# A change to a kernel

A Trainium2 kernel in raw Bass for eight cores. Each change is traced through the code before it is run; then its result is given, and at the end why.

## The inputs

The reference program's inputs, by name, type and shape, before any split over the cores:

~~~text
x: float32 [16, 1024, 256]
adj: float32 [16, 1024, 1024]
nodemask: int32 [16, 1024]
L0_gnn_W: float32 [256, 256]
L0_gnn_a1: float32 [256]
L0_gnn_a2: float32 [256]
L0_gnn_g1: float32 [1024]
L0_gnn_b1: float32 [1024]
L0_gnn_g2: float32 [1024]
L0_gnn_b2: float32 [1024]
L0_gnn_g3: float32 [256]
L0_gnn_b3: float32 [256]
L1_gnn_eps: float32 [1]
L1_gnn_W1: float32 [256, 512]
L1_gnn_b1: float32 [512]
L1_gnn_W2: float32 [512, 256]
L1_gnn_b2: float32 [256]
L2_gnn_W: float32 [256, 256]
L3_gnn_weight: float32 [256, 256]
L3_gnn_bias: float32 [256]
~~~

## The kernel

This version passes the check below. Parts that the changes do not touch are left out, as marked.

~~~python
import math
from contextlib import ExitStack
import concourse.bass as bass
from concourse import mybir
ACT = mybir.ActivationFunctionType
ALU = mybir.AluOpType
F32 = mybir.dt.float32
F16 = mybir.dt.float16
BF16 = mybir.dt.bfloat16
I32 = mybir.dt.int32
AX = mybir.AxisListType.X
P = 128
CORES = 8
# ... lines 14 to 21 left out
        self.B, self.N, self.D = x.shape
        self.H = w1.shape[1]
        self.T = self.N // P
# ... lines 25 to 52 left out
def nodes_block(nc, S, x, wt, w, a12, keep, wh_dram, wh_stored):
    B, N, D, T, KD = S.B, S.N, S.D, S.T, S.KD
# ... lines 55 to 58 left out
    with ExitStack() as ctx:
        sb = lambda name, shape, dt: ctx.enter_context(nc.sbuf_tensor(name, shape, dt))
        ps = lambda name, shape, dt: ctx.enter_context(nc.psum_tensor(name, shape, dt))
        sem = lambda name: ctx.enter_context(nc.semaphore(name))
# ... lines 63 to 91 left out
        h_ready, h_turned, hth_ready, htl_ready = sem("a_h_ready"), sem("a_h_turned"), sem("a_hth_ready"), sem("a_htl_ready")
# ... lines 93 to 97 left out
        nodes = lambda k: slice(k * N // 2, (k + 1) * N // 2)
# ... lines 99 to 104 left out
        def _(e):
# ... lines 106 to 113 left out
            for i in range(-2, B):
                if i + 2 + XS < B:
                    e.wait_ge(h_ready, (i + 3) * T)
# ... lines 117 to 122 left out
        def _(e):
# ... lines 124 to 132 left out
            for b in range(B):
                e.wait_ge(ln_var, b + 1)
                after(e, h_ready, (b - 1) * T)
                e.tensor_tensor(rstd[:, b % 2, :], ve[:], keep["minus_half"][:, 0:T], ALU.pow).then_inc(ln_rstd, 1)
        @block.vector
        def _(e):
            def shifts(b):
                e.wait_ge(ln_rstd, b + 1)
                after(e, h_ready, (b - 1) * T)
# ... lines 142 to 150 left out
            def wh_low(b, g):
# ... lines 152 to 155 left out
                parts, whole = tiles_of(whs, b, g, True)
                e.tensor_tensor(parts[:, :, 1, :], whole, parts[:, :, 0, :], ALU.subtract).then_inc(low_done, 1)
# ... lines 158 to 178 left out
            for c, col in enumerate((keep["ecol"], keep["fcol"])):
                e.tensor_tensor(col[:].rearrange("p t b -> p b t"), ef_ps[:, :, :, c], ef_low[:, :, :, c], ALU.add)
        @block.scalar
        def _(e):
            def h_values(b, tiles):
# ... lines 184 to 186 left out
                for t in tiles:
                    e.activation(h[:, t, :], xin[b % XS][:, t, :], ACT.Relu, bias=shift[:, b % 2, t:t + 1],
                                 scale=rstd[:, b % 2, t:t + 1]).then_inc(h_ready, 1)
# ... lines 190 to 195 left out
            def take(b, g):
# ... lines 197 to 202 left out
                if g in LOW:
                    parts, whole = tiles_of(whs if b else wh, b, g, True)
                    e.activation(parts[:, :, 0, :] if b else parts, whole, ACT.Copy).then_inc(high_done, 1)
# ... lines 206 to 216 left out
        def _(e):
# ... lines 218 to 224 left out
            def turn(b, k):
                e.wait_ge(h_ready, (b + 1) * T)
# ... lines 227 to 231 left out
            def products(dst, parts):
                for n, (ht, part) in enumerate(parts):
                    mm = e.matmul(dst[:, 0:part.shape[-1]], ht, part, start=(n == 0), stop=(n == len(parts) - 1), skip_group_check=True)
                return mm
            def ef(b):
                for t in range(T):
                    tile = slice(t * P, (t + 1) * P)
                    mm = products(ef_ps[:, b, t, :], [part for k in range(KD) for part in (
                        (hth[b % 2][:, k, tile], u_parts[:, k, :]), (htl[b % 2][:, k, tile], u_parts[:, k, 0:2]))])
                mm.then_inc(ef_graphs, 1)
            def wh_pairs(b, gs):
                for g in gs:
                    if b * G + g >= BANKS:
                        after_pair(e, *divmod(b * G + g - BANKS, G))
                    for t in (g, g + G):
                        hi, lo = (part[b % 2][:, :, t * P:(t + 1) * P] for part in (hth, htl))
                        mm = products(bank_of(b, g)[:, t // G, :], [part for k in range(KD) for part in (
# ... lines 249 to 267 left out
def tables_block(nc, S, vecs, keep, ahead, first_logits, wh_stored, wh_dram, e_dram, tau_dram, adj_t):
    B, N, T = S.B, S.N, S.T
# ... lines 270 to 272 left out
    with ExitStack() as ctx:
        sb = lambda name, shape, dt: ctx.enter_context(nc.sbuf_tensor(name, shape, dt))
        ps = lambda name, shape, dt: ctx.enter_context(nc.psum_tensor(name, shape, dt))
        sem = lambda name: ctx.enter_context(nc.semaphore(name))
# ... lines 277 to 290 left out
        D = sb("b_D", [P, T, B], F32)
# ... lines 292 to 334 left out
        def _(e):
# ... lines 336 to 350 left out
            for stored in wh_stored:
                e.wait_ge(stored, 16 * (B // 2))
# ... lines 353 to 402 left out
        def _(e):
            for b in range(B):
                e.wait_ge(tau_loaded[b % TAUS], (b // TAUS + 1) * 16)
                for k, t in enumerate(SIGNED):
# ... lines 407 to 416 left out
        def _(e):
# ... lines 418 to 470 left out
            parts = [put(e.tensor_copy(cell(k), src)) for k, c, src in srcs]
            lefts = []
            for (k, c, src), part in zip(srcs, parts):
                need(part)
# ... lines 475 to 489 left out
            parts = [put(e.tensor_copy(cell(k + 1), left[:, c])) for k, c, src in srcs]
# ... lines 491 to 495 left out
            for (k, c, src), part in zip(srcs, parts):
                need(part)
# ... lines 498 to 507 left out
            e.tensor_scalar(mom[:, SIGNED.start:SIGNED.stop:SIGNED.step, :, 0:7], mom[:, SIGNED.start:SIGNED.stop:SIGNED.step, :, 0:7],
# ... lines 509 to 540 left out
            for b in range(B):
                e.wait_ge(tau_loaded[b % TAUS], (b // TAUS + 1) * 16)
                for k, t in enumerate(COMPARED):
# ... lines 544 to 650 left out
def attend_block(nc, S, keep, ahead, first_logits, wh_dram, e_dram, z_dram, g3b3, early, x, adj_t, weights):
    B, N, D, T, KD, OWN = S.B, S.N, S.D, S.T, S.KD, S.OWN
# ... lines 653 to 657 left out
    with ExitStack() as ctx:
        sb = lambda name, shape, dt: ctx.enter_context(nc.sbuf_tensor(name, shape, dt))
        ps = lambda name, shape, dt: ctx.enter_context(nc.psum_tensor(name, shape, dt))
        sem = lambda name: ctx.enter_context(nc.semaphore(name))
# ... lines 662 to 705 left out
        half = lambda h: slice(h * HALF, (h + 1) * HALF)
        here = lambda b: 0 <= b < B
        @block.sync
        def _(e):
# ... lines 710 to 717 left out
            for g in range(TILES):
# ... lines 719 to 731 left out
                if t == 5 and FIRST_EARLY <= b < FIRST_EARLY + 4:
                    q, h = divmod(b - FIRST_EARLY, 2)
                    part = slice(h * T // 2, (h + 1) * T // 2)
                    e.dma_start(early["zx"][q][:, part, :],
                                x[q].rearrange("(t p) d -> p t d", p=P)[:, part, :]).then_inc(early_loaded, 16)
# ... lines 737 to 750 left out
            def add(b, t):
                if here(b):
                    add_prob(e, b, t)
# ... lines 754 to 765 left out
        def _(e):
            def products(b, t):
# ... lines 768 to 776 left out
                for o in range(KD):
                    if t == 0:
                        after(e, u_taken, (b - 1) * KD + o + 1)
                    own = slice(o * P, (o + 1) * P)
# ... lines 781 to 786 left out
                    for n, (w, p, h) in enumerate(terms):
# ... lines 788 to 990 left out
            def add(b, t):
                if here(b):
                    add_prob(e, b, t)
# ... lines 994 to 1151 left out
def layers_block(nc, S, x, adj, adj_t, mask, b1c, b2r, b3r, eps, keep, ahead, early, out):
    B, N, D, T, KD, H, KH = S.OWN, S.N, S.D, S.T, S.KD, S.H, S.KH
# ... lines 1154 to 1174 left out
    for q in range(2):
        order += [("sup", q, g) for g in range(2)] + [("out", q, 0)]
        order += turned_in(3, 1) if q == 0 else []
        order += [("out", q, 1)]
    place = {key: n for n, key in enumerate(order)}
    with ExitStack() as ctx:
        sb = lambda name, shape, dt: ctx.enter_context(nc.sbuf_tensor(name, shape, dt))
        ps = lambda name, shape, dt: ctx.enter_context(nc.psum_tensor(name, shape, dt))
        sem = lambda name: ctx.enter_context(nc.semaphore(name))
        ident, ident16, norm3 = keep["ident"], keep["ident16"], keep["norm3"]
        two = lambda name, shape, dt: [sb(f"d_{name}{q}", shape, dt) for q in range(2)]
        xs = [ahead["wh"][0], early["x1"]]
        adjt, y, own = early["adjt"], early["y"], early["own"]
        hh, hl = two("hh", [P, T, D], F16), two("hl", [P, T, D], F16)
        hth = [ahead["wh"][1][:].rearrange("p t d -> p (t d)").bitcast(F16).rearrange("p (q k n) -> p q k n", q=2, k=KD)[:, q] for q in range(2)]
        htl = [ahead["eb"][q][:].bitcast(F16).rearrange("p (k n) -> p k n", k=KD) for q in range(2)]
        zx = early["zx"]
        zparts = [zx[q][:].rearrange("p t d -> p (t d)").bitcast(F16).rearrange("p (c k n) -> p c k n", c=2, k=KD) for q in range(2)]
        zh, zl = [v[:, 0] for v in zparts], [v[:, 1] for v in zparts]
        hidh, hidl = two("hidh", [P, KH, N], F16), two("hidl", [P, KH, N], F16)
        in_f32 = lambda buf: buf[:].rearrange("p f n -> p (f n)").bitcast(F32).rearrange("p (k n) -> p k n", k=KD)
        elu, up = [in_f32(hidh[q]) for q in range(2)], [in_f32(hidl[q]) for q in range(2)]
        suph = [hidh[q][:].rearrange("p f n -> p (f n)")[:, 0:T * D].rearrange("p (t d) -> p t d", t=T) for q in range(2)]
        supl = [hidl[q][:].rearrange("p f n -> p (f n)")[:, 0:T * D].rearrange("p (t d) -> p t d", t=T) for q in range(2)]
        kept, neg = two("kept", [P, N], BF16), two("neg", [P, N], BF16)
        maski = sb("d_maski", [P, N], I32)
        z, tmp = (own[q][:].rearrange("p k n -> p (k n)").rearrange("p (t d) -> p t d", t=T) for q in range(2))
        hid32 = tmp.rearrange("p t d -> p (t d)").rearrange("p (a n) -> p a n", a=2)
        adjr = ahead["adjr"]
        h32 = {(1, 0): z, (1, 1): z, (2, 0): z, (2, 1): tmp, (3, 0): tmp, (3, 1): tmp}
        normed = lambda layer, q: (zx if layer == 1 else xs)[q]
        pth, ptl = sb("d_pth", [P, 2, T, P], F16), sb("d_ptl", [P, 2, T, P], F16)
        w1h, w1l = sb("d_w1h", [P, KD, H], F16), sb("d_w1l", [P, KD, H], F16)
        w2h, w2l = sb("d_w2h", [P, KH, D], F16), sb("d_w2l", [P, KH, D], F16)
        wlh, wll = sb("d_wlh", [P, KD, D], F16), sb("d_wll", [P, KD, D], F16)
        w3h, w3l = sb("d_w3h", [P, KD, D], F16), sb("d_w3l", [P, KD, D], F16)
        b1 = sb("d_b1", [P, KH], F32)
        bias = sb("d_bias", [P, 2, D], F32)
        wide_bias = lambda n: bias[:, n, :].unsqueeze(1).to_broadcast([P, T, D])
        eps1 = sb("d_eps1", [P, 1], F32)
        diah, dial = sb("d_diah", [P, P], F16), sb("d_dial", [P, P], F16)
        st, small, sums = sb("d_st", [P, T, 6], F32), sb("d_small", [P, 4, T], F32), sb("d_sums", [P, T], F32)
        ve, rstd, shift = (sb(f"d_{n}", [P, T], F32) for n in ("ve", "rstd", "shift"))
        rowmax, negmax = sb("d_rowmax", [P, 2], F32), sb("d_negmax", [P, 2], F32)
        rowsum, rinv = sb("d_rowsum", [P, 4], F32), sb("d_rinv", [P, 4], F32)
        bank = [ps(f"d_bank{k}", [P, N], F32) for k in range(BANKS)]
        dia32 = keep["C"][:].rearrange("p t b -> p (t b)")
        w_hi, w_lo, setup = sem("d_w_hi"), sem("d_w_lo"), sem("d_setup")
        consts_loaded, bias_added = sem("d_consts_loaded"), sem("d_bias_added")
        norm_exp, norm_up, elu_up = sem("d_norm_exp"), sem("d_norm_up"), sem("d_elu_up")
        x_moved = sem("d_x_moved")
        adjt_loaded = [[sem(f"d_adjt_loaded{q}{h}") for h in range(2)] for q in range(2)]
        row_loaded = [sem(f"d_row_loaded{k}") for k in range(RING)]
        row_kept = sem("d_row_kept")
        mask_loaded, neg_ready, kept_ready = sem("d_mask_loaded"), sem("d_neg_ready"), sem("d_kept_ready")
        ln_stats, ln_small, ln_var = sem("d_ln_stats"), sem("d_ln_small"), sem("d_ln_var")
        ln_rstd, ln_shift = sem("d_ln_rstd"), sem("d_ln_shift")
        h_ready, hh_ready, hl_ready = sem("d_h_ready"), sem("d_hh_ready"), sem("d_hl_ready")
        bank_full, bank_free = sem("d_bank_full"), sem("d_bank_free")
        hi_done = sem("d_hi_done")
        first_ends, first_var, first_rstd, first_shift, first_hh = (
            sem(f"d_first_{n}") for n in ("ends", "var", "rstd", "shift", "hh"))
        hid32_done, hidh_done = sem("d_hid32_done"), sem("d_hidh_done")
# ... lines 1238 to 1243 stand in the diff
        free = lambda key: place[key] + 1 + BANKS
        hi = lambda key: highs.index(key) + 1
        tile = lambda key: bank[place[key] % BANKS]
        ln = lambda layer, q: 2 * (layer - 1) + q
        sims = lambda q, s: q * T + s
        @block.sync
        def _(e):
            for dst, src in ((b1[:], b1c), (eps1[:], eps.partition_broadcast(P)), (bias[:, 0, :], b2r[0].partition_broadcast(P)),
                             (bias[:, 1, :], b3r[0].partition_broadcast(P))):
                e.dma_start(dst, src).then_inc(consts_loaded, 16)
            def load_row(g):
                q, s = g // T, g % T
                e.dma_start(adjr[:, g % RING, :], adj[q, s * P:(s + 1) * P, :]).then_inc(row_loaded[g % RING], 16)
            for g in range(RING):
                load_row(g)
            for q in range(2):
                after(e, neg_ready, q)
                e.dma_start(maski[:], mask[q].partition_broadcast(P)).then_inc(mask_loaded, 16)
            for g in range(RING, 2 * T):
                p = g - RING
                e.wait_ge(bank_free, free(("sim", p // T, p % T)))
# ... lines 1265 to 1274 stand in the diff
                part = slice(h * (N // 2), (h + 1) * (N // 2))
                rows = adj_t[q].rearrange("(t p) n -> p t n", p=P)
                e.dma_start(adjt[q][:, tiles, part], rows[:, tiles, part]).then_inc(adjt_loaded[q][h], 16)
            def rstds(n):
                e.wait_ge(ln_var, n + 1)
# ... lines 1280 to 1286 stand in the diff
                for s in range(first, past):
                    g = q * T + s
                    e.wait_ge(row_loaded[g % RING], 16 * (g // RING + 1))
                    row = adjr[:, g % RING, :]
                    e.tensor_tensor(row, row, kept[q][:], ALU.mult).then_inc(row_kept, 1)
            for q in range(2):
                for h in range(2):
                    load_adjt(q, h, slice(T - 1, T))
            for h in range(2):
                mine = slice(h * T // 2, (h + 1) * T // 2)
                e.wait_ge(first_var, h + 1)
                e.tensor_tensor(rstd[:, mine], ve[:, mine], keep["minus_half"][:, mine], ALU.pow).then_inc(first_rstd, 1)
            rstds(ln(1, 1))
            rstds(ln(2, 0))
            mask_rows(0, 0, 6)
            rstds(ln(2, 1))
            mask_rows(0, 6, T)
            mask_rows(1, 0, 6)
            rstds(ln(3, 0))
            mask_rows(1, 6, T)
            add_bias3(0)
            rstds(ln(3, 1))
            add_bias3(1)
        @block.tensor
        def _(e):
            def into(key):
                e.wait_ge(bank_free, place[key] + 1)
                return tile(key)
            def products(dst, parts, last):
                for n, (a, m) in enumerate(parts):
                    mm = e.matmul(dst, a, m, start=(n == 0), stop=(n == len(parts) - 1))
                if last:
                    mm.then_inc(bank_full, 1)
            def add_products(dst, parts, first=False, last=False):
                for n, (a, m) in enumerate(parts):
                    mm = e.matmul(dst, a, m, start=(first and n == 0), stop=(last and n == len(parts) - 1), skip_group_check=True)
                return mm
            halves = [slice(h * 512, (h + 1) * 512) for h in range(N // 512)]
            cut = lambda n: slice(n * P, (n + 1) * P)
            def by_columns(keys, parts, ready):
                for step in range(2):
                    e.wait_ge(*ready[step])
                    for key in keys:
                        dst = tile(key) if step else into(key)
                        for half in halves:
# ... lines 1332 to 1347 stand in the diff
                    dst = into(("up", 0, g))
                    for k in range(KD):
                        e.wait_ge(elu_up, KD * g + k + 1)
                        for t in range(T // 2):
                            mm = e.transpose(dst[:, t * D + k * P:t * D + (k + 1) * P], elu[0][:, k, cut(g * T // 2 + t)], ident[:])
                    mm.then_inc(bank_full, 1)
            def ups(q):
                for k in range(KD):
                    e.wait_ge(elu_up, 2 * KD + k + 1)
                    for g in range(2):
                        dst = tile(("up", q, g)) if k else into(("up", q, g))
                        for t in range(T // 2):
                            mm = e.transpose(dst[:, t * D + k * P:t * D + (k + 1) * P], elu[q][:, k, cut(g * T // 2 + t)], ident[:])
                        if k == KD - 1:
                            mm.then_inc(bank_full, 1)
            def turns(q, layer):
                for name, src, ready in (("hi", hh[q], hh_ready), ("lo", hl[q], hl_ready)):
                    dst = into((f"{name}{layer}", q, 0))
                    dst = dst[:].bitcast(F16).rearrange("p (k n) -> p k n", k=KD)
                    e.wait_ge(ready, ln(layer, q) + 1)
                    for k in range(KD):
                        for t in range(T):
                            mm = e.transpose(dst[:, k, cut(t)], src[:, t, cut(k)], ident16[:])
                    mm.then_inc(bank_full, 1)
            def mlp(key, step, t):
                fs = (KH - 1,) if step else range(KH - 1)
                return [(a[key[1]][:, f, cut(t)], w[:, f, :]) for f in fs for a, w in ((hidh, w2h), (hidh, w2l), (hidl, w2h))]
            def values(q, r):
                dst = into(("pv", q, r))
                e.wait_ge(bank_free, free(("turn", q, r)))
                products(dst[:, 0:D], [(a[:, r % 2, t, :], m[q][:, t, :]) for t in range(T)
                                       for a, m in ((pth, hh), (pth, hl), (ptl, hh))], True)
            def aggregate_first():
                rows = [into(("agg", 0, d)) for d in range(KD)]
                for g in range(2):
                    e.wait_ge(first_hh, g + 1)
                    for d in range(KD):
                        for h, half in enumerate(halves):
                            if g == 0 and d == 0:
                                e.wait_ge(adjt_loaded[0][h], 16)
                            for t in range(g * T // 2, (g + 1) * T // 2):
                                e.matmul(rows[d][:, half], hh[0][:, t, cut(d)], adjt[0][:, t, half], skip_group_check=True,
                                         start=(t == 0), stop=False)
                ups(1)
                e.wait_ge(setup, 4)
                for d in range(KD):
                    for t in range(T):
                        for dia in (diah, dial):
                            e.matmul(rows[d][:, cut(t)], hh[0][:, t, cut(d)], dia[:], start=False, stop=False, skip_group_check=True)
                e.wait_ge(hl_ready, ln(1, 0) + 1)
                for d in range(KD):
                    for h, half in enumerate(halves):
                        for t in range(T):
                            e.matmul(rows[d][:, half], hl[0][:, t, cut(d)], adjt[0][:, t, half], skip_group_check=True,
                                     start=False, stop=False)
                    for t in range(T):
                        mm = e.matmul(rows[d][:, cut(t)], hl[0][:, t, cut(d)], diah[:], start=False, stop=(t % (T // 2) == T // 2 - 1),
                                      skip_group_check=True)
                    mm.then_inc(bank_full, 1)
            def layer1(q):
                if q == 0:
                    aggregate_first()
                for d in range(KD if q else 0):
                    key = ("agg", q, d)
                    dst = into(key)
                    for a, ready, dias in ((hh[q], hh_ready, (diah, dial)), (hl[q], hl_ready, (diah,))):
                        if d == 0:
                            e.wait_ge(ready, ln(1, q) + 1)
                        for h, half in enumerate(halves):
# ... lines 1417 to 1423 left out
                                    mm = e.matmul(dst[:, cut(t)], a[:, t, cut(d)], dia[:], start=False,
                                                  stop=(a is hl[q] and t == (h + 1) * T // 2 - 1), skip_group_check=True)
                    mm.then_inc(bank_full, 1)
                e.wait_ge(w_lo, 1)
                def hid(key, step, half):
                    return [(w[:, step, cut(key[2])], m[q][:, step, half]) for w, m in ((w1h, zh), (w1l, zh), (w1h, zl))]
                by_columns([("hid", q, f) for f in range(2)], hid,
                           [(bank_free, free(("agg", q, 0))), (bank_free, free(("agg", q, 1)))])
                for f in range(2, KH):
                    key = ("hid", q, f)
                    dst = into(key)
                    for h, half in enumerate(halves):
                        products(dst[:, half], hid(key, 0, half) + hid(key, 1, half), h == len(halves) - 1)
                if q == 1:
                    turns(0, 2)
                e.wait_ge(w_lo, 2)
                by_rows([("mlp", q, 0)], mlp, [(bank_free, free(("hid", q, KH - 2))), (bank_free, free(("hid", q, KH - 1)))])
                if q == 0:
                    by_rows([("mlp", 0, 1)], mlp, [None, None])
            def layer2(q):
                e.wait_ge(bank_free, free(("lo2", q, 0)))
                e.wait_ge(w_lo, 3)
                for d in range(KD):
                    dst = into(("int", q, d))
                    for h, half in enumerate(halves):
                        products(dst[:, half], [(w[:, k, cut(d)], m[q][:, k, half]) for k in range(KD)
                                                for w, m in ((wlh, hth), (wlh, htl), (wll, hth))], h == len(halves) - 1)
                def sim(key, step, half):
                    return [(a[q][:, step, cut(key[2])], m[q][:, step, half])
                            for a, m in ((zh, hth), (zh, htl), (zl, hth))]
                by_columns([("sim", q, s) for s in range(2)], sim,
                           [(bank_free, free(("int", q, 0))), (bank_free, free(("int", q, 1)))])
                for s in range(2, T + 3):
                    if s < T:
                        key = ("sim", q, s)
                        dst = into(key)
                        for h, half in enumerate(halves):
                            products(dst[:, half], sim(key, 0, half) + sim(key, 1, half), h == len(halves) - 1)
                    if s == COVER_AT and q == 0:
                        by_rows([COVER[0]], mlp, [None, None])
                    elif s == COVER_AT:
                        values(0, T - 1)
                    if s <= T + 1:
                        r = s - 2
                        dst = into(("turn", q, r))
                        e.wait_ge(prob_done, sims(q, r) + 1)
                        for t in range(T):
                            mm = e.transpose(dst[:, cut(t)], y[:, r % 2, cut(t)], ident[:])
                        mm.then_inc(bank_full, 1)
                    if s == T + 1:
                        turns(*((1, 2), (0, 3))[q])
                    if s >= 3 and ("pv", q, s - 3) not in COVER:
                        values(q, s - 3)
            def layer3(q):
                e.wait_ge(bank_free, free(("lo3", q, 0)))
                e.wait_ge(w_lo, 4)
                for g in range(2):
                    dst = into(("sup", q, g))
                    for t in range(T // 2):
                        products(dst[:, t * D:(t + 1) * D],
                                 [(a[q][:, k, cut(g * T // 2 + t)], w[:, k, :]) for k in range(KD)
                                  for a, w in ((hth, w3h), (hth, w3l), (htl, w3h))], t == T // 2 - 1)
                def outs(key, step, t):
                    return [(adjt[q][:, m, cut(t)], sp[:, m, :]) for m in range(step * T // 2, (step + 1) * T // 2)
# ... lines 1488 to 1495 stand in the diff
                    layer(q)
        @block.scalar
        def _(e):
            def exps(q):
                for k in range(KD):
                    e.activation(elu[q][:, k, :], own[q][:, k, :], ACT.Exp, bias=norm3[:, 1, k:k + 1],
                                 scale=norm3[:, 0, k:k + 1]).then_inc(norm_exp, 1)
            def first_exps():
                for half in (slice(0, N // 2), slice(N // 2, N)):
                    for k in range(KD):
                        e.activation(elu[0][:, k, half], own[0][:, k, half], ACT.Exp, bias=norm3[:, 1, k:k + 1],
                                     scale=norm3[:, 0, k:k + 1]).then_inc(norm_exp, 1)
            def first_h():
                for h in range(2):
                    e.wait_ge(first_shift, h + 1)
                    for t in range(h * T // 2, (h + 1) * T // 2):
                        last = e.activation(hh[0][:, t, :], zx[0][:, t, :], ACT.Relu, bias=shift[:, t:t + 1], scale=rstd[:, t:t + 1])
                    last.then_inc(first_hh, 1)
                for t in range(T):
                    e.activation(z[:, t, :], zx[0][:, t, :], ACT.Relu, bias=shift[:, t:t + 1], scale=rstd[:, t:t + 1]).then_inc(h_ready, 1)
            def h_values(layer, q):
                n = ln(layer, q)
                if (layer, q) in ((1, 1), (2, 0)):
                    e.wait_ge(hl_ready, n)
                e.wait_ge(ln_shift, n + 1)
                for t in range(T):
                    e.activation(h32[layer, q][:, t, :], normed(layer, q)[:, t, :], ACT.Relu, bias=shift[:, t:t + 1],
                                 scale=rstd[:, t:t + 1]).then_inc(h_ready, 1)
            def h_high(layer, q):
                n = ln(layer, q)
                e.wait_ge(h_ready, n * T + T)
                e.activation(hh[q][:], h32[layer, q], ACT.Copy).then_inc(hh_ready, 1)
            def high(key, dst, src):
                e.wait_ge(bank_full, full(key))
                e.activation(dst, src, ACT.Copy).then_inc(hi_done, 1)
            def turned(q, layer):
                key = (f"hi{layer}", q, 0)
                high(key, hth[q], tile(key)[:].bitcast(F16).rearrange("p (k n) -> p k n", k=KD))
            def layer1(q):
                n, m = ((1, 1), (2, 0))[q]
                e.wait_ge(x_moved, q + 1)
                high(("agg", q, 0), zh[q][:, 0, :], tile(("agg", q, 0))[:])
                if q == 1:
                    h_values(n, m)
                high(("agg", q, 1), zh[q][:, 1, :], tile(("agg", q, 1))[:])
                if q == 0:
                    h_values(n, m)
                else:
                    h_high(n, m)
                for f in range(KH):
                    key = ("hid", q, f)
                    e.wait_ge(bank_full, full(key))
                    if f >= 2 or q == 1:
                        e.wait_ge(bank_free, free(("hid", q, f - 2) if f >= 2 else ("hid", 0, f + 2)))
                    else:
                        e.wait_ge(hl_ready, ln(1, 0) + 1)
                    e.activation(hid32[:, f % 2, :], tile(key)[:], ACT.Relu, bias=b1[:, f:f + 1]).then_inc(hid32_done, 1)
                    if (q, f) == (0, 1):
                        h_high(n, m)
                if q == 1:
                    turned(0, 2)
            def layer2(q):
                n, m = ((2, 1), (3, 0))[q]
# ... lines 1559 to 1591 left out
        def _(e):
# ... lines 1593 to 1602 left out
            def elu_part(q, k, part, n):
                e.tensor_scalar(up[q][:, k, part], own[q][:, k, part], norm3[:, 0, k:k + 1], norm3[:, 2, k:k + 1],
# ... lines 1605 to 1607 left out
                e.scalar_tensor_tensor(elu[q][:, k, part], elu[q][:, k, part], 1.0, up[q][:, k, part],
                                       ALU.min, ALU.max).then_inc(elu_up, 1)
            def first_half_stats(g):
                mine = slice(g * T // 2, (g + 1) * T // 2)
# ... lines 1612 to 1624 left out
            def first_shifts(g):
                mine = slice(g * T // 2, (g + 1) * T // 2)
# ... lines 1627 to 1633 left out
            def first_stats(q):
                for g in range(2):
                    first_x(q, g)
                for g in range(2):
                    e.wait_ge(bank_free, free(("up", q, g)))
                    stats_part(1, q, range(g * T // 2, (g + 1) * T // 2))
            def stats(layer, q):
                row_stats(e, ln(layer, q), T, D, lambda t: normed(layer, q)[:, t, :], st, small, sums, ve,
                          (ln_stats, ln_small, ln_var))
            def stats_part(layer, q, rows):
                for t in rows:
                    e.bn_stats(st[:, t, :], normed(layer, q)[:, t, :]).then_inc(ln_stats, 1)
                if rows[-1] == T - 1:
                    row_stats_end(e, ln(layer, q), T, D, st, small, sums, ve, (ln_stats, ln_small, ln_var))
            def shifts(layer, q):
                n = ln(layer, q)
                e.wait_ge(ln_rstd, n + 1)
                e.scalar_tensor_tensor(shift[:], sums[:], -0.5, rstd[:], ALU.mult, ALU.mult).then_inc(ln_shift, 1)
            def h_low(layer, q):
                e.wait_ge(hh_ready, ln(layer, q) + 1)
                e.tensor_tensor(hl[q][:], h32[layer, q], hh[q][:], ALU.subtract).then_inc(hl_ready, 1)
            def low(key, dst, src, high):
                e.wait_ge(hi_done, hi(key))
                e.tensor_tensor(dst, src, high, ALU.subtract).then_inc(bank_free, 1)
            def z_low(key):
                name, q, d = key
                low(key, zl[q][:, d, :], tile(key)[:], zh[q][:, d, :])
            def hidden_low(q, f):
                n = q * KH + f
                e.wait_ge(hid32_done, n + 1)
                e.tensor_copy(hidh[q][:, f, :], hid32[:, f % 2, :]).then_inc(hidh_done, 1)
                e.wait_ge(hidh_done, n + 1)
                e.tensor_tensor(hidl[q][:, f, :], hid32[:, f % 2, :], hidh[q][:, f, :], ALU.subtract).then_inc(bank_free, 1)
            def sup_low(q, g):
                key = ("sup", q, g)
                part = slice(g * T // 2, (g + 1) * T // 2)
                low(key, supl[q][:, part, :], tile(key)[:].rearrange("p (t d) -> p t d", d=D), suph[q][:, part, :])
            def inverse(q, r):
                e.wait_ge(prob_done, sims(q, r) + 1)
                e.reciprocal(rinv[:, r % 4:r % 4 + 1], rowsum[:, r % 4:r % 4 + 1]).then_inc(rinv_done, 1)
            def turned(q, layer):
                key = (f"lo{layer}", q, 0)
                e.wait_ge(hi_done, hi((f"hi{layer}", q, 0)))
                e.wait_ge(bank_full, full(key))
                e.tensor_copy(htl[q], tile(key)[:].bitcast(F16).rearrange("p (k n) -> p k n", k=KD)).then_inc(bank_free, 2)
            def add(key, q, g):
                e.wait_ge(bank_full, full(key))
                if key[0] == "out":
                    e.wait_ge(bias_added, q + 1)
                rows = xs[q][:, g * T // 2:(g + 1) * T // 2, :]
                e.tensor_tensor(rows, tile(key)[:].rearrange("p (t d) -> p t d", d=D), rows, ALU.add).then_inc(bank_free, 1)
            def masks(q):
                e.wait_ge(mask_loaded, q * 16 + 16)
                e.tensor_scalar(neg[q][:], maski[:], 0, NEG, ALU.is_equal, ALU.mult).then_inc(neg_ready, 1)
                e.wait_ge(neg_ready, q + 1)
                e.tensor_scalar(kept[q][:], neg[q][:], 0.0, None, ALU.is_equal).then_inc(kept_ready, 1)
            def move_x(q):
                e.wait_ge(bank_free, free(("up", q, 1)))
                e.tensor_tensor(xs[q][:], zx[q][:], wide_bias(0), ALU.add).then_inc(x_moved, 1)
            def layer1(q):
                norm = ((1, 1), (2, 0))[q]
                if q == 1:
                    stats(2, 0)
                z_low(("agg", q, 0))
# ... lines 1698 to 1704 stand in the diff
                    hidden_low(q, f)
                if q == 0:
                    h_low(1, 1)
                    move_x(1)
# ... lines 1709 to 1714 stand in the diff
                    e.wait_ge(bank_free, free(("mlp", 0, 1)))
            def values(q, r):
                e.wait_ge(rinv_done, sims(q, r) + 1)
                e.wait_ge(bank_full, full(("pv", q, r)))
                e.scalar_tensor_tensor(xs[q][:, r, :], tile(("pv", q, r))[:, 0:D], rinv[:, r % 4:r % 4 + 1],
                                       xs[q][:, r, :], ALU.mult, ALU.add).then_inc(bank_free, 1)
            def layer2(q):
                norm = ((2, 1), (3, 0))[q]
                for d in range(KD):
                    z_low(("int", q, d))
                for s in range(T + 3):
                    if s < T:
                        key = ("sim", q, s)
                        n = sims(q, s)
                        e.wait_ge(bank_full, full(key))
                        e.wait_ge(row_kept, n + 1)
                        if s >= 2:
                            e.wait_ge(bank_full, full(("turn", q, s - 2)))
                        e.tensor_tensor(y[:, s % 2, :], tile(key)[:], adjr[:, (q * T + s) % RING, :], ALU.mult).then_inc(bank_free, 1)
                        e.wait_ge(bank_free, free(key))
                        if s >= 2:
                            inverse(q, s - 2)
                        e.tensor_tensor_reduce(y[:, s % 2, :], y[:, s % 2, :], neg[q][:], 1.0, -BIG,
                                               ALU.add, ALU.max, rowmax[:, s % 2:s % 2 + 1]).then_inc(max_found, 1)
                        e.wait_ge(max_found, n + 1)
                        e.tensor_scalar(negmax[:, s % 2:s % 2 + 1], rowmax[:, s % 2:s % 2 + 1], -1.0, None,
                                        ALU.mult).then_inc(max_done, 1)
                    if s == COVER_AT:
                        if q == 0:
                            add(COVER[0], 1, 1)
                        else:
                            values(0, T - 1)
                        e.wait_ge(bank_free, free(COVER[q]))
                    if 2 <= s <= T + 1:
                        r = s - 2
                        if s >= T:
                            inverse(q, r)
                        key = ("turn", q, r)
                        low(key, ptl[:, r % 2], tile(key)[:].rearrange("p (t n) -> p t n", t=T), pth[:, r % 2])
                    if s == T + 1:
                        turned(*((1, 2), (0, 3))[q])
                    if s >= 3 and ("pv", q, s - 3) not in COVER:
                        values(q, s - 3)
                    if 3 <= s < 5:
                        stats_part(*norm, range((s - 3) * 4, (s - 2) * 4))
                    if s == 5:
                        shifts(*norm)
                    if s == 7:
                        h_low(*norm)
                if q == 1:
                    e.wait_ge(bank_free, free(("pv", 1, T - 1)))
            def layer3(q):
                if q == 0:
                    stats(3, 1)
                    sup_low(q, 0)
                    shifts(3, 1)
                    sup_low(q, 1)
                    h_low(3, 1)
                    add(("out", 0, 0), 0, 0)
                    turned(1, 3)
                    add(("out", 0, 1), 0, 1)
# ... lines 1776 to 1783 stand in the diff
                    split(e, h[:], l[:], early["weights"][n], (w_hi, n + 1), w_lo)
            def first_low():
                e.wait_ge(first_hh, 2)
                e.wait_ge(h_ready, T)
                e.tensor_tensor(hl[0][:], z, hh[0][:], ALU.subtract).then_inc(hl_ready, 1)
                e.sem_inc(hh_ready, 1)
            for g in range(2):
                for k in range(KD):
                    elu_part(0, k, slice(g * N // 2, (g + 1) * N // 2), KD * g + k)
            first_x(0, 0)
            first_half_stats(0)
            first_x(0, 1)
            first_shifts(0)
            first_half_stats(1)
            identity_parts()
            first_shifts(1)
            e.sem_inc(ln_small, 5)
            e.sem_inc(ln_var, 1)
            e.sem_inc(ln_rstd, 1)
            e.sem_inc(ln_shift, 1)
            for k in range(KD):
                elu_part(1, k, slice(0, N), 2 * KD + k)
            weight_parts((0,))
            first_low()
            move_x(0)
            first_stats(1)
            for layer in (layer1, layer2, layer3):
                for q in range(2):
                    layer(q)
def graph_layers(nc, x, adj, adj_t, mask, wt, w, a12, vecs, g3b3, w1, w2, wl2, w3, b1c, b2r, b3r, eps, out):
    S = Shapes(x, w1)
    B, N, D, T, KD = S.B, S.N, S.D, S.T, S.KD
    dram = lambda name, shape, dt: nc.dram_tensor(name, shape, dt, kind="Internal").ap()
    wh_dram = dram("wh_dram", [B, P, T, D], F32)
    e_dram = dram("e_dram", [P, P], F32)
    tau_dram = dram("tau_dram", [P, P], F32)
    z_dram = dram("z_dram", [B, T, P], F32)
    with ExitStack() as ctx:
        sb = lambda name, shape, dt: ctx.enter_context(nc.sbuf_tensor(name, shape, dt))
        wh_stored = [ctx.enter_context(nc.semaphore(f"wh_stored{q}")) for q in range(2)]
        keep = {
            "ident": sb("ident", [P, P], F32),
            "ident16": sb("ident16", [P, P], F16),
            "ones": sb("ones", [P, P], F32),
            "minus_half": sb("minus_half", [P, T], F32),
            "norm3": sb("norm3", [P, 3, KD], F32),
            "rA": sb("relu_scale", [P, T], F32),
            "sg": sb("bend_sign", [P, T], F32),
            "rC": sb("relu_bias", [P, T, B], F32),
            "al": sb("line_scale", [P, T, B], F32),
            "shift": sb("exp_bias", [P, T, B], F32),
        }
        ahead = {
            "eb": [sb(f"eb{q}", [P, N], F32) for q in range(2)],
            "wh": [sb(f"wh{q}", [P, T, D], F32) for q in range(2)],
            "adjr": sb("adjr", [P, ADJ, N], F32),
            "e_loaded": [ctx.enter_context(nc.semaphore(f"e_loaded{q}")) for q in range(2)],
            "wh_loaded": [ctx.enter_context(nc.semaphore(f"wh_loaded{q}")) for q in range(2)],
            "adj_loaded": [ctx.enter_context(nc.semaphore(f"adj_loaded{k}")) for k in range(ADJ)],
        }
        keep["ecol"] = sb("ecol", [P, T, B], F32)
        keep["fcol"] = sb("fcol", [P, T, B], F32)
        keep["C"] = sb("att_shift", [P, T, B], F32)
# ... lines 1847 to 1866 left out
def kernel(**inputs):
# ... lines 1868 to 1896 left out
    def of_core(c):
        each = {k: np.roll(arrays[k], -c * own, axis=0) for k in rotated}
        each.update({k: arrays[k][c * own:(c + 1) * own] for k in mine})
        return {k: np.ascontiguousarray(each.get(k, arrays[k])) for k in arrays}
# ... lines 1901 to 1904 left out
    result = run_bass_kernel_spmd(nc, cores, core_ids=list(range(CORES)))
    return np.concatenate([result.results[c]["out"] for c in range(CORES)], axis=0)
~~~

## The check

Each version is built for the chip and then run in the instruction-level simulator with its race detector on. The run must end, and the outputs must be finite and agree with the reference within bounds. A version can fail by a data race, a semaphore race, a deadlock, NaN or inf, wrong values, a read of memory that it has not written, or a refusal by the build. The simulator fills memory that was never written with NaN and refuses most reads of bytes that still belong to an earlier tile. The race detector takes semaphore waits and drains, with what follows from them, as order. Queue order serves between TensorE's matmuls and transposes, except in the row-tile case below; on another engine it does not order a compute instruction's write after an earlier compute instruction's read, whatever the distance. It also counts as data races, when nothing orders them, two engines on one PSUM bank and 32-partition quadrant, reads included; two matmuls from different row tiles of one tiling mode into one bank and quadrant; and two Pool instructions in which different Q7 cores both read or both write the same 16 partitions, the cores being counted from each operand's start partition. A wait on an engine's compute instruction covers its earlier compute instructions. Most reads of SBUF or PSUM bytes last written under another tensor's name are refused, padding included.

## Change 1, to the kernel above

~~~diff
--- before.py
+++ after.py
@@ -1238,6 +1238,8 @@
         max_found = sem("d_max_found")
         max_done, prob_done, rinv_done = sem("d_max_done"), sem("d_prob_done"), sem("d_rinv_done")
         stored = sem("d_stored")
+        last_rows, last_added = sem("d_last_rows"), sem("d_last_added")
+        LAST = (slice(T // 2, T - 1), slice(T - 1, T))
         block = ctx.enter_context(nc.Block())
         highs = [key for key in order if key[0] in ("agg", "hi2", "int", "turn", "hi3", "sup")]
         full = lambda key: place[key] + 1
@@ -1265,10 +1267,13 @@
                 load_row(g)
             for q in range(2):
                 result = out[q].rearrange("(t p) d -> p t d", p=P)
-                for g, part in enumerate((slice(0, T // 2), slice(T // 2, T))):
+                for g, part in enumerate((slice(0, T // 2), slice(T // 2, T))[:2 - q]):
                     e.wait_ge(bank_free, free(("out", q, g)))
                     e.dma_start(result[:, part, :], xs[q][:, part, :]).then_inc(stored, 16)
-            e.wait_ge(stored, 16 * 4)
+            for n, part in enumerate(LAST):
+                e.wait_ge(last_added, n + 1)
+                e.dma_start(result[:, part, :], xs[1][:, part, :]).then_inc(stored, 16)
+            e.wait_ge(stored, 16 * (3 + len(LAST)))
         @block.gpsimd
         def _(e):
             def load_adjt(q, h, tiles):
@@ -1280,7 +1285,7 @@
                 after(e, h_ready, n * T)
                 e.tensor_tensor(rstd[:], ve[:], keep["minus_half"][:, 0:T], ALU.pow).then_inc(ln_rstd, 1)
             def add_bias3(q):
-                e.wait_ge(h_ready, (ln(3, q) + 1) * T)
+                e.wait_ge(hl_ready, ln(3, q) + 1)
                 e.tensor_tensor(xs[q][:], xs[q][:], wide_bias(1), ALU.add).then_inc(bias_added, 1)
             def mask_rows(q, first, past):
                 e.wait_ge(kept_ready, q + 1)
@@ -1332,16 +1337,18 @@
                             mm = add_products(dst[:, half], parts(key, step, half), first=(step == 0), last=(step == 1))
                         if step == 1:
                             mm.then_inc(bank_full, 1)
-            def by_rows(keys, parts, ready):
+            def by_rows(keys, parts, ready, steps=(0, 1), each=None):
                 per_bank = 512 // D
-                for step in range(2):
+                for step in steps:
                     e.wait_ge(*ready[step]) if ready[step] else None
                     for key in keys:
                         dst = tile(key) if step else into(key)
                         for t in range(T // 2):
                             mm = add_products(dst[:, t * D:(t + 1) * D], parts(key, step, key[2] * T // 2 + t),
                                               first=(step == 0 and t % per_bank == 0), last=(step == 1))
-                        if step == 1:
+                            if each and step == 1:
+                                mm.then_inc(each, 1)
+                        if step == 1 and not each:
                             mm.then_inc(bank_full, 1)
             def first_ups():
                 for g in range(2):
@@ -1488,8 +1495,11 @@
                             for sp in (suph[q], supl[q])]
                 by_rows([("out", q, 0)], outs, [(bank_free, free(("sup", q, 0))), (bank_free, free(("sup", q, 1)))])
                 if q == 0:
+                    by_rows([("out", 0, 1)], outs, [None, None], steps=(0,))
                     turns(1, 3)
-                by_rows([("out", q, 1)], outs, [None, None])
+                    by_rows([("out", 0, 1)], outs, [None, None], steps=(1,))
+                else:
+                    by_rows([("out", 1, 1)], outs, [None, None], each=last_rows)
             first_ups()
             for layer in (layer1, layer2, layer3):
                 for q in range(2):
@@ -1698,7 +1708,7 @@
                 shifts(*norm)
                 z_low(("agg", q, 1))
                 if q == 0:
-                    weight_parts((1, 2, 3))
+                    weight_parts((1,))
                 if q == 1:
                     h_low(2, 0)
                 for f in range(KH):
@@ -1709,6 +1719,8 @@
                 else:
                     turned(0, 2)
                 masks(q)
+                if q == 0:
+                    weight_parts((2, 3))
                 for g in range(2 - q):
                     add(("mlp", q, g), q, g)
                 if q == 0:
@@ -1776,8 +1788,12 @@
                 else:
                     for g in range(2):
                         sup_low(q, g)
-                    for g in range(2):
-                        add(("out", 1, g), 1, g)
+                    add(("out", 1, 0), 1, 0)
+                    sums1 = tile(("out", 1, 1))[:].rearrange("p (t d) -> p t d", d=D)
+                    for part in LAST:
+                        e.wait_ge(last_rows, part.stop - T // 2)
+                        e.tensor_tensor(xs[1][:, part, :], sums1[:, part.start - T // 2:part.stop - T // 2, :], xs[1][:, part, :],
+                                        ALU.add).then_inc(last_added, 1)
             def weight_parts(ns):
                 for n in ns:
                     h, l = ((w1h, w1l), (w2h, w2l), (wlh, wll), (w3h, w3l))[n]
~~~

### Trace

1. The hunks, in order.
 - (a) New semaphores `last_rows`, `last_added`; `LAST = (slice(T // 2, T - 1), slice(T - 1, T))`.
 - (b) Sync: output DMAs for q=1 cover g=0 only, then one DMA per part of `LAST` after `last_added`; the final wait is `16 * (3 + len(LAST))`.
 - (c) Pool: `add_bias3` waits on `hl_ready` instead of `h_ready`, before rewriting `xs[q]`.
 - (d) `by_rows` gains `steps` and `each`; with `each`, every row tile of step 1 increments it and `bank_full` is not incremented.
 - (e) TensorE `layer3`: `("out", 0, 1)` step 0 moves before `turns(1, 3)`, step 1 after; `("out", 1, 1)` uses `each=last_rows`.
 - (f) Vector: `weight_parts((1, 2, 3))` becomes `(1,)`, with `(2, 3)` after `masks(0)`.
 - (g) Vector: `add(("out", 1, 1), 1, 1)` becomes two adds over `LAST`, gated by `last_rows`, incrementing `last_added`.

2. Sizes. `dia32` flattens `keep["C"]` of `[P, T, B]` and is used beside `[P, P]` diagonals, so T·B = 128. Two own graphs on each of 8 cores give B = 16, hence T = 8 and N = 1024. `tile(...)[:].rearrange("p (t d) -> p t d", d=D)` over 1024 columns is added to T // 2 = 4 rows, so D = 256. One `bank[k]` is `[P, 1024]` F32, 4 KiB per partition. The Trainium skill's PSUM page gives a hardware bank as 2 KiB, 512 fp32 columns, so a `bank[k]` spans two hardware banks. `per_bank = 512 // D` = 2 agrees: row tiles 0, 1 lie in the first and 2, 3 in the second.

3. Hunk (b). For q=0 the slice `[:2]` keeps two DMAs, and for q=1 `[:1]` keeps one: three. `LAST` adds two, so five DMAs give 80 = 16·(3+2). The total is only awaited in full. The ranges stored are q=0 rows 0..7, q=1 rows 0..3, then 4..6, then 7: every row once. While rows 4..6 are being stored, the Vector add may write row 7 only, which is disjoint. This closes.

4. Hunk (c). Does the later wait still cover all readers of `xs[q]`? `h_low(3, q)` waits `hh_ready`, which `h_high` gives after waiting for all of `h_ready` of that layer; `hl_ready` therefore implies the scalar reads are finished. The count: `first_low` makes 1, then (1,1), (2,0), (2,1), (3,0), (3,1) make 2 to 6. `ln(3,0)+1` = 5 and `ln(3,1)+1` = 6 match.
 Can it close a cycle? Value 5 comes from `h_low(*norm)` at s == 7 of `layer2(1)`, before any Vector wait on `bias_added`. Pool then runs `rstds(ln(3, 1))`, which Vector needs in `shifts(3, 1)`; 5 is already given by then. Value 6 comes from `h_low(3, 1)`, which stands before the first `add(("out", ...))`. No cycle.

5. Hunk (e), q=0. Let sup(0,0) have place p. Taking `turned_in` as the hi and lo keys, as `then_inc(bank_free, 2)` in `turned` suggests, the places are sup1 p+1, out00 p+2, hi3 p+3, lo3 p+4, out01 p+5. `into(("out", 0, 1))` waits `bank_free` ≥ p+6, the freeing of sup1, whose `tile` slot is shared. The preceding `by_rows` already waited `free(("sup", 0, 1))` = p+6. So step 0 does not stall.
 `turns(1, 3)` writes slots of p+3 and p+4, different from p+5 modulo 4. The fp16 transposes clear written bits in their own banks only, so the partial sums of out01 survive. In step 0, `first` sets start at t = 0 and 2, once per hardware bank; step 1 has start false. `bank_full` still rises in order out00, hi3, lo3, out01, because step 0 increments nothing. Vector frees in the order out00, turned, out01. This closes.

6. Hunk (f). `w_lo` is still produced in order 0, 1, 2, 3. `by_rows` for mlp waits `w_lo` 2, met by `weight_parts((1,))` before the hidden tiles. `layer2` and `layer3` wait 3 and 4, produced after `masks(0)`. Everything Vector waits on before that point needs only `w_lo` 2. No cycle; the body of `split` is left out, and its arguments are unchanged.

7. Hunks (d) and (g), counting. In `by_rows([("out", 1, 1)], outs, [None, None], each=last_rows)`, the increment stands inside `for t in range(T // 2)`, on the last matmul of step 1 for that t. So `last_rows` is 1 after t=0, 2 after t=1, 3 after t=2, 4 after t=3. Vector waits `part.stop - T // 2`: 7−4 = 3, then 8−4 = 4. Both are reachable. The missing `bank_full` has no other waiter: ("out",1,1) is last in `order`, and Vector no longer calls `add` for it. `bias_added` is covered too: `add(("out", 1, 0), 1, 0)` waits for 2 on the same queue, and that Pool add covers all of `xs[1]`.

8. Are the PSUM accesses of the two engines apart, though? The first Vector add, released at `last_rows` ≥ 3, reads `sums1[:, 0:3, :]`, columns 0..767. Columns 512..767 are row tile t=2, in the second hardware bank. At that moment TensorE goes on to t=3 of step 1: matmuls for m = 4..7 with `suph[1]` and `supl[1]`, eight of them, into `dst[:, 768:1024]`. That is the same second bank, on all 128 partitions, hence all four quadrants.

9. Does anything order them? The t=3 matmuls follow t=2 on TensorE with no wait between: `ready[1]` is None and is consulted only before the loop. Vector's wait covers t=2 and earlier matmuls, not t=3, whose completion makes `last_rows` 4. That value is awaited only before the second add. So neither the read precedes the writes nor the writes the read. The bytes differ, but the PSUM page says a different address in the same bank and quadrant still collides and that the guard must be by bank and quadrant. The replaced `add` waited for `bank_full`, which came after all four rows; that protection is gone.

10. The second add waits 4, after all matmuls, so it is clean. The first would also be clean for rows 0 and 1 alone; it is the inclusion of row 2 that meets row 3's bank. Operands are otherwise legal: one PSUM input, SBUF output on Vector.

11. Weighing. Steps 3 to 7 leave no cycle, no mismatched count and no unwritten read. Step 9 leaves a Vector read and TensorE writes on one bank and quadrant unordered on every schedule, which the check counts as a data race. The forecast is a PSUM bank conflict between the first `LAST` add and the t=3 matmuls of `("out", 1, 1)`.

Verdict before the run: it fails with a data race (chance of passing: 3 in 100).

### Result

The version failed with a data race.

~~~text
PsumBankConflict: PSUM bank conflict (core 0): DVE READ(d_bank3) and the earlier PE WRITE(d_bank3) both use PSUM bank 7, partitions 0-31, and nothing orders them: the earlier instruction is PE instruction #5179 and engine DVE is only synchronized with PE instructions through #5171.
Prior Instruction I-10688 :  PE Matmult out=[dt.float32@d_bank3_set+768:[[1024, 128], [1, 256]]] in=[dt.float16@d_hidl1_set+1792:[[4096, 128], [1, 256]], dt.float16@d_adjt1_set+8064:[[8192, 128], [1, 128]]] start_tensor_calc=False stop_tensor_calc=True tile_size=(128, 128) tile_position=(0, 0)  update:S[d_last_rows]++1
Current Instruction I-11453 : DVE TensorTensor wait:S[d_last_rows]>=3 out=[dt.float32@d_x1_set+1024:[[2048, 128], [1, 768]]] in=[dt.float32@d_bank3_set:[[1024, 128], [1, 768]], dt.float32@d_x1_set+1024:[[2048, 128], [1, 768]]] op=AluOpType.add  update:S[d_last_added]++1
~~~

## Trying a fix

Steps 8 and 9 found this fault: PE #5179, at `d_bank3_set+768`, is t=3's last matmul, eight after #5171, which `last_rows` 3 covers; the DVE read of 768 columns includes row tile 2 in bank 7. `LAST` must split at the bank boundary.

~~~diff
--- before.py
+++ after.py
@@ -1240,5 +1240,5 @@
         stored = sem("d_stored")
         last_rows, last_added = sem("d_last_rows"), sem("d_last_added")
-        LAST = (slice(T // 2, T - 1), slice(T - 1, T))
+        LAST = (slice(T // 2, T - 2), slice(T - 2, T))
         block = ctx.enter_context(nc.Block())
         highs = [key for key in order if key[0] in ("agg", "hi2", "int", "turn", "hi3", "sup")]
~~~

The first add now waits for `last_rows` 2 and reads columns 0 to 511, bank 6, while the remaining matmuls for t=2 and t=3 write bank 7. The second waits for 4 and reads bank 7 after them. The stores still cover rows 4..5 and 6..7 once, and `len(LAST)` stays 2, so the final count holds. A fault hidden in the last add or stores is the small remaining risk. Chance of passing: 95 in 100.

The patched version passed the check.

The run confirms that nothing unordered is left between the Vector adds and the last matmuls in the simulator; the patched version was not run on a chip. The patch cures the fault by moving the boundary and adds no wait. It gives up one row of the intended overlap: row 6 is now added and stored with row 7, after the last matmul. No other printed place needs mending. Hunks (c), (e) and (f) passed only together, so none is proven alone.

## Why change 1 failed

The rule that decides the case is the one on the Trainium skill's PSUM page: two engines need order per bank and 32-partition quadrant, not per address. A partial read of a PSUM tile may therefore start early only if every matmul still to come into a bank and quadrant that it reads is ordered after the read. Before the change, `add` waited on `bank_full`, which rose only after all four row tiles. The page measures collisions for a TensorE write against a VectorE read, even at disjoint columns: where the accesses overlap in time, a chip would be harmed too (not run).

The trace in hindsight. Steps 8 and 9 decided it, and both hold; the run of the failing version bears out their count of matmuls, and the patched version passed once the split fell on the bank boundary.

Step 4 speaks of layer 3 only, and there its chain from `h_ready` through `h_high` and `h_low` to `hl_ready` holds in the printed code.

Step 5 inferred the `turned_in` places, and step 6 rested on the left-out `split`. The patched version keeps these hunks, so the simulator raised nothing against them. No second fault showed.

To carry over. When a wait for a whole PSUM tile is split into waits on its rows, check each partial read against the matmuls still to come. Where nothing orders them after the read, they must write other 2 KiB banks or other quadrants than those it reads; other columns of the same bank are not enough. Here all the row tiles use all four quadrants, so the early read had to end on the bank boundary.
